# A change to a kernel

A Trainium2 kernel in Tile for eight cores. Each change is traced through the code before it is run; then its result is given, and at the end why.

## The inputs

From the reference program:

~~~python
kernel_name = 'mk_prb_d2_jaxref_r8_1bbb47'
~~~

The reference program's inputs, by name, type and shape, before any split over the cores:

~~~text
L0_attn_x: bfloat16 [2, 1024, 256]
L0_attn_Wq: bfloat16 [256, 256]
L0_attn_bq: bfloat16 [256]
L0_attn_Wk: bfloat16 [256, 64]
L0_attn_bk: bfloat16 [64]
L0_attn_Wv: bfloat16 [256, 64]
L0_attn_bv: bfloat16 [64]
L0_attn_Wo: bfloat16 [256, 256]
L0_attn_bo: bfloat16 [256]
L0_ffn_w_gating: bfloat16 [2, 256, 1024]
L0_ffn_w_linear: bfloat16 [1024, 256]
L1_attn_wq: bfloat16 [256, 256]
L1_attn_wk: bfloat16 [256, 256]
L1_attn_wv: bfloat16 [256, 256]
L1_attn_wo: bfloat16 [256, 256]
L1_attn_inv_freq: bfloat16 [8]
L1_ffn_w_gate_up: bfloat16 [2048, 256]
L1_ffn_w_proj: bfloat16 [256, 1024]
~~~

## The kernel

This version passes the check below. Parts that the changes do not touch are left out, as marked.

~~~python
import math
import ml_dtypes
import numpy as np
import concourse.bass as bass
from concourse import mybir
BF = mybir.dt.bfloat16
F32 = mybir.dt.float32
I32 = mybir.dt.int32
I16 = mybir.dt.int16
ALU = mybir.AluOpType
ACTF = mybir.ActivationFunctionType
AX = mybir.AxisListType
ALLC = ("core_a", "core_b", "hbm")
SHIFTROW = -56.0
BIG = 2.0 ** 100
NPAIR = 9
def input_shard_spec():
    return {
        "L0_attn_x": ("core_a", None, None),
        "L0_ffn_w_gating": (None, None, ALLC),
        "L0_ffn_w_linear": (ALLC, None),
        "L1_ffn_w_gate_up": (ALLC, None),
        "L1_ffn_w_proj": (None, ALLC),
        "L1_attn_wq": (ALLC, None),
        "L1_attn_wk": (ALLC, None),
        "L1_attn_wv": (ALLC, None),
        "L1_attn_wo": (ALLC, None),
    }
def _pair_block(j, i):
    return j - i if i <= j else i - j - 1
# ... lines 31 to 46 left out
def kernel(tc, ins, outs):
# ... lines 48 to 55 left out
    slot = np.arange(128) % 8
    onehot = (slot[None, :] == np.arange(8)[:, None]).astype(np.float32)
    msk = np.zeros((128, 706), np.float32)
    for j in range(4):
        msk[32 * j:32 * j + 8, 0:128] = onehot
        msk[32 * j:32 * j + 8, 128:640] = np.tile(-BIG * (1.0 - onehot), (1, 4))
# ... lines 62 to 66 left out
    wo_scr = nc.dram_tensor("wo_scr", [256, 256], BF)
    qkv_scr = [nc.dram_tensor("qkv_scr%d" % w, [256, 256], BF) for w in range(3)]
# ... lines 69 to 72 left out
    def ind(pj, i):
        return (pj * (-1) + (i + 7)) >> 3
    def block(pj, i):
        if i == 0:
            return pj
        if i >= 4:
            return pj * (-1) + (i - 1)
        t = ind(pj, i)
        return (pj + (-i)) + t * (pj * (-2) + (2 * i - 1))
    from contextlib import ExitStack
    with ExitStack() as es:
        sb = es.enter_context(tc.tile_pool(name="sb", bufs=1))
        wk_pool = es.enter_context(tc.tile_pool(name="wk", bufs=2))
        pP = es.enter_context(tc.tile_pool(name="pP", bufs=14))
        ps = es.enter_context(tc.tile_pool(name="ps", bufs=1, space=bass.MemoryType.PSUM))
        ET = mybir.EngineType
        es.enter_context(tc.manual_schedule(engines={ET.PE, ET.Activation, ET.DVE, ET.Pool}))
        def st_tile(shape, dt=F32, name="st"):
            return ps.tile(shape, dt, tag="st", bufs=3, name=name)
        def mm_tile(shape, dt=F32, name="mm"):
            return ps.tile(shape, dt, tag="mm", bufs=1, name=name)
        V = nc.vector
        S = nc.scalar
        G = nc.gpsimd
        PE = nc.tensor
        xs = sb.tile([128, NPAIR, 256], BF, name="xs")
        xin = ins["L0_attn_x"]
        def load_x(eng, pj, i):
            b = block(pj, i)
            if not isinstance(b, int):
                b = b.with_bounds(min_val=0, max_val=7)
            eng.dma_start(out=xs[:, i, :], in_=xin[0, bass.ds(b * 128, 128), :])
        tab = sb.tile([128, NPAIR, 18], F32, name="tab")
        cstt = sb.tile([128, 256], BF, name="cstt")
        wkv = sb.tile([128, 2, 128], BF, name="wkv")
        wq = sb.tile([128, 2, 256], BF, name="wq")
        brow = sb.tile([128, 640], BF, name="brow")
        wo = sb.tile([128, 2, 256], BF, name="wo")
        raw0 = sb.tile([128, 768], BF, name="raw0")
        raw1 = sb.tile([128, 768], BF, name="raw1")
        raw2 = sb.tile([128, 256], BF, name="raw2")
        epst = sb.tile([128, 1], F32, name="epst")
        V.memset(epst[:], 1e-5)
        dum = sb.tile([128, 4], F32, name="dum")
        S.activation(dum[:, 0:1], epst[:], ACTF.Sqrt)
        mhalf = sb.tile([128, 4], F32, name="mhalf")
        kpad = sb.tile([128, NPAIR, 8, 32], BF, name="kpad")
        S.memzero(brow[:])
        S.memzero(kpad[:, 1:8].rearrange("p a b d -> p (a b d)"))
        WQE = nc.gpsimd
# ... lines 123 to 125 left out
        WQE.dma_start(out=wq[:], in_=ins["L0_attn_Wq"].rearrange("(c p) n -> p c n", p=128))
        bias = lambda nm, o, n: nc.sync.dma_start(out=brow[0:1, o:o + n], in_=ins[nm][:].unsqueeze(0))
        load_x(nc.sync, pid_s, 0)
        load_x(nc.scalar, pid_a, 8)
# ... lines 130 to 141 left out
        G.dma_start(out=raw0[:, 512:768], in_=ins["L0_ffn_w_linear"][:, :])
# ... lines 143 to 148 left out
        nc.sync.dma_start(out=wo[:], in_=ins["L0_attn_Wo"].rearrange("(c p) n -> p c n", p=128))
        nc.sync.dma_start(out=brow[0:1, 384:640], in_=ins["L0_attn_bo"][:].unsqueeze(0))
        mskt = sb.tile([128, 706], BF, name="mskt")
        nc.sync.dma_start(out=mskt[:], in_=msk_d[:, :])
        ident = cstt[:, 0:128]
        tri = cstt[:, 128:256]
        ones = sb.tile([128, 128], BF, name="ones")
        V.memset(ones[:], 0.0)
        V.memset(ones[0:1, :], 1.0)
        zrow = sb.tile([1, 128], BF, name="zrow")
        V.memset(zrow[:], 0.0)
        onec = sb.tile([128, 1], BF, name="onec")
        V.memset(onec[:], 1.0)
        qpad = sb.tile([128, 2, 8, 4, 32], BF, name="qpad")
# ... lines 163 to 168 left out
        mv = sb.tile([128, NPAIR, 2], F32, name="mv")
        rstd = sb.tile([128, NPAIR], F32, name="rstd")
        nmr = sb.tile([128, NPAIR], F32, name="nmr")
        xn = sb.tile([128, NPAIR, 256], BF, name="xn")
        xnT = sb.tile([128, NPAIR, 2, 128], BF, name="xnT")
        qT = sb.tile([128, 2, 2, 4, 128], BF, name="qT")
        kT = sb.tile([128, NPAIR, 2, 128], BF, name="kT")
        vab = sb.tile([128, NPAIR, 8, 18], BF, name="vab")
        qsel = sb.tile([128, 3, 2, 4, 128], BF, name="qsel")
        mA = tab[:, :, 16:17]
        mB = tab[:, :, 17:18]
        def stats(t):
            st6 = wk_pool.tile([128, 6], F32, tag="st6", bufs=4, name="st6")
            V.bn_stats(st6[:], xs[:, t, :])
            V.bn_aggr(mv[:, t, :], st6[:])
        def pool_rsqrt(dst, var, n, add):
            a = wk_pool.tile([128, n], F32, tag="nwa", name="nwa")
            G.tensor_scalar(out=a[:], in0=var, scalar1=1.0, scalar2=add, op0=ALU.mult, op1=ALU.add)
            G.tensor_tensor(out=dst, in0=a[:], in1=mhalf[:, 0:n], op=ALU.pow)
        def xnorm(eng, t, dst=None):
            eng.tensor_scalar(out=xn[:, t, :] if dst is None else dst, in0=xs[:, t, :], scalar1=mv[:, t, 0:1], scalar2=rstd[:, t:t + 1], op0=ALU.subtract, op1=ALU.mult)
        def swap_rope(src, tabs, dst, shape, tagp):
            t1 = wk_pool.tile([128] + shape, F32, tag=tagp + "1", name="t1")
            t2 = wk_pool.tile([128] + shape, F32, tag=tagp + "2", name="t2")
            V.tensor_tensor(out=t1[:], in0=src, in1=tabs(0, 8, 1), op=ALU.mult)
            ix = (slice(None),) * len(shape)
            for e in range(2):
                V.tensor_tensor(out=t2[ix + (slice(e, None, 2),)], in0=src[ix + (slice(1 - e, None, 2),)], in1=tabs(8 + e, 16, 2), op=ALU.mult)
            V.tensor_tensor(out=dst, in0=t1[:], in1=t2[:], op=ALU.add)
        def kv_mm(pk, a, t):
            for kc in range(2):
                PE.matmul(pk[:, a, 0:128], lhsT=xnT[:, t, kc, :], rhs=wkv[:, kc, :], start=(kc == 0), stop=False)
            PE.matmul(pk[:, a, 0:128], lhsT=ones[:], rhs=brow[:, 0:128], start=False, stop=True)
        def sl(t0, T, step):
            return slice(t0, t0 + (T - 1) * step + 1, step)
        def k_side(pk, t0, T, step):
            ts = sl(t0, T, step)
            kv = pk[:, 0:T, 0:64].rearrange("p t (h d) -> p t h d", d=8)
            swap_rope(kv, lambda a, b, st: tab[:, ts, a:b:st].unsqueeze(2).to_broadcast([128, T, 8, (b - a + st - 1) // st]), kpad[:, ts, :, 0:8], [T, 8, 8], "rk%d" % T)
        def v_side(pk, t0, T, step, halves):
            ts = sl(t0, T, step)
            vv = pk[:, 0:T, 64:128].rearrange("p t (h d) -> p t h d", d=8)
            if "A" in halves:
                V.tensor_tensor(out=vab[:, ts, :, 0:8], in0=vv, in1=mA[:, ts].unsqueeze(2).to_broadcast([128, T, 8, 8]), op=ALU.mult)
            if "B" in halves:
                V.tensor_tensor(out=vab[:, ts, :, 9:17], in0=vv, in1=mB[:, ts].unsqueeze(2).to_broadcast([128, T, 8, 8]), op=ALU.mult)
        def k_tr(ptk, a, t):
            for s in range(2):
                PE.transpose(ptk[:, a, s, :], kpad[:, t, 4 * s:4 * s + 4, :].rearrange("p j d -> p (j d)"), ident)
        pay0 = sb.tile([128, 768], BF, name="pay0")
        pay1 = sb.tile([128, 1024], BF, name="pay1")
        gat0 = sb.tile([128, 8, 768], BF, name="gat0")
        gat1 = sb.tile([128, 8, 1024], BF, name="gat1")
        def weights0_a():
            e = sb.tile([128, 768], BF, name="w8e")
            V.tensor_scalar(out=e[:].bitcast(I16), in0=raw0[:].bitcast(I16), scalar1=0x7F80, scalar2=None, op0=ALU.bitwise_and)
            V.tensor_scalar(out=e[:], in0=e[:], scalar1=float(2.0 ** -6), scalar2=1.5 * 2.0 ** 4, op0=ALU.max, op1=ALU.mult)
            w0[0] = e
        def weights0_b():
            e = w0[0]
            t = sb.tile([128, 768], BF, name="w8t")
            G.tensor_tensor(out=t[:], in0=raw0[:], in1=e[:], op=ALU.add)
            rs67()
            G.tensor_tensor(out=pay0[:], in0=t[:], in1=e[:], op=ALU.subtract)
            G.tensor_scalar(out=pay0[:, 512:768], in0=pay0[:, 512:768], scalar1=0.5, scalar2=1.0, op0=ALU.mult, op1=ALU.mult)
        own = (0, 8)
        for t in own:
            stats(t)
            S.activation(rstd[:, t:t + 1], mv[:, t, 1:2], ACTF.Sqrt, bias=epst[:])
        pt2 = mm_tile([128, 2, 2, 128], BF, name="pt2")
        for a, t in enumerate(own):
            V.reciprocal(rstd[:, t:t + 1], rstd[:, t:t + 1])
# ... lines 241 to 243 left out
        V.tensor_copy(out=xnT[:, 0], in_=pt2[:, 0])
        S.copy(out=xnT[:, 8], in_=pt2[:, 1])
        S.activation(dum[:, 1:2], epst[:], ACTF.Exp)
        stats(4)
        stats(5)
        pool_rsqrt(rstd[:, 4:6], mv[:, 4:6, 1], 2, 1e-5)
        xnorm(G, 4)
        xnorm(G, 5)
        G.tensor_copy(out=vab[:, :, :, 8], in_=mA.to_broadcast([128, NPAIR, 8]))
        G.tensor_copy(out=vab[:, :, :, 17], in_=mB.to_broadcast([128, NPAIR, 8]))
        ffi = []
        xf = wk_pool.tile([128, 2, 256], F32, tag="xf", bufs=1, name="xf")
# ... lines 256 to 258 left out
        bqp = brow[:, 128:384].rearrange("p (s j g d) -> p s g j d", s=2, j=4, g=4)
        pa = [st_tile([128, 2, 512], F32, name="pa%d" % c) for c in range(2)]
        def q_mm(c):
            for s in range(2):
                o = pa[c][:, 1, 128 * s:128 * s + 128].rearrange("p (g j d) -> p g j d", g=4, j=4)
                for kc in range(2):
                    PE.matmul(o, lhsT=xnT[:, own[c], kc, :], rhs=wqp[:, kc, s], start=(kc == 0), stop=False)
                PE.matmul(o, lhsT=ones[:], rhs=bqp[:, s], start=False, stop=True)
        def kv_own(c):
            for kc in range(2):
                PE.matmul(pa[c][:, 0, 0:128], lhsT=xnT[:, own[c], kc, :], rhs=wkv[:, kc, :], start=(kc == 0), stop=False)
            PE.matmul(pa[c][:, 0, 0:128], lhsT=ones[:], rhs=brow[:, 0:128], start=False, stop=True)
        def q_rope(c, s0, n):
            swap_rope(pa[c][:, 1, 128 * s0:128 * s0 + 128 * n].rearrange("p (x d) -> p x d", d=8), lambda a, b, st: tab[:, own[c], a:b:st].unsqueeze(1).to_broadcast([128, 16 * n, (b - a + st - 1) // st]),
                      qpad[:, c, 4 * s0:4 * s0 + 4 * n, :, 0:8].rearrange("p x j d -> p (x j) d"), [16 * n, 8], "rq%d" % n)
        def k_own(c):
            kv = pa[c][:, 0, 0:64].rearrange("p (h d) -> p h d", d=8)
            swap_rope(kv, lambda x, y, st: tab[:, own[c], x:y:st].unsqueeze(1).to_broadcast([128, 8, (y - x + st - 1) // st]), kpad[:, own[c], :, 0:8], [8, 8], "rko")
        def v_own(c):
            V.tensor_tensor(out=vab[:, own[c], :, 9 * c:9 * c + 8], in0=pa[c][:, 0, 64:128].rearrange("p (h d) -> p h d", d=8), in1=(mB if c else mA)[:, own[c]].unsqueeze(1).to_broadcast([128, 8, 8]), op=ALU.mult)
        def q_tr(ptq, c, s0, n):
            for x in range(4 * s0, 4 * s0 + 4 * n):
                PE.transpose(ptq[:, x, :], qpad[:, c, x].rearrange("p j d -> p (j d)"), ident)
# ... lines 282 to 287 left out
        ptk0 = ps.tile([128, 2, 128], BF, tag="acc", name="ptk0")
        k_tr(ptk0[:].unsqueeze(1), 0, 0)
        q_rope(0, 0, 1)
        ptq0 = mm_tile([128, 8, 128], BF, name="ptq0")
        q_tr(ptq0, 0, 0, 1)
        S.copy(out=kT[:, 0], in_=ptk0[:])
# ... lines 294 to 296 left out
        def own8a():
            q_tr(ptq0, 0, 1, 1)
            k_own(1)
            ptk8 = ps.tile([128, 2, 128], BF, tag="acc", name="ptk8")
            k_tr(ptk8[:].unsqueeze(1), 0, 8)
            q_rope(1, 0, 2)
            v_own(1)
            V.tensor_copy(out=qT[:, 0, 1], in_=ptq0[:, 4:8])
            V.tensor_copy(out=kT[:, 8], in_=ptk8[:])
            weights0_a()
            stats(6)
            stats(7)
        def own8b():
            ptq1 = mm_tile([128, 8, 128], BF, name="ptq1")
            q_tr(ptq1, 1, 0, 2)
            V.tensor_copy(out=qT[:, 1].rearrange("p s g n -> p (s g) n"), in_=ptq1[:])
        def rs67():
            pool_rsqrt(rstd[:, 6:8], mv[:, 6:8, 1], 2, 1e-5)
        def xn67():
            for t in (6, 7):
                xnorm(V, t)
        def q_select():
            for i in (1, 2, 3):
                ci = ind(pid_v, i).with_bounds(min_val=0, max_val=1)
                V.tensor_copy(out=qsel[:, i - 1].rearrange("p s g n -> p (s g n)"), in_=qT[:, bass.ds(ci, 1)].rearrange("p c s g n -> p (c s g n)"))
        oN = sb.tile([128, 2, 256], BF, name="oN")
        oT = sb.tile([128, 2, 256], BF, name="oT")
        last_pair = 3
        accs = {}
        def s_exp(m, s, i):
            sps = [st_tile([128, 2, 512], name="sp") for _ in range(2)]
            for j in range(4):
                if i == 0:
# ... lines 330 to 336 left out
            for jj in range(2):
                P = pP.tile([128, 2, 4, 128], BF, tag="P", name="P")
                S.activation(P[:].rearrange("p a g n -> p (a g n)"), sps[jj][:].rearrange("p a n -> p (a n)"), ACTF.Exp, scale=1.0 / math.sqrt(8.0))
                Ps.append(P)
            return Ps
        def mask(P, eng):
            eng.tensor_tensor(out=P[:].rearrange("p a g n -> p (a g) n"), in0=P[:].rearrange("p a g n -> p (a g) n"), in1=tri.unsqueeze(1).to_broadcast([128, 8, 128]), op=ALU.mult)
        def acc_init(s):
            accs[s] = ps.tile([128, 16, 18], F32, tag="acc", name="acc%d" % s)
            PE.matmul(accs[s][:].rearrange("p a b -> p (a b)"), lhsT=zrow[:], rhs=brow[0:1, 0:288], start=True, stop=False, skip_group_check=True)
        def pv(s, i, jj, P):
            lo, hi = (0, 9) if i == 0 else ((9, 18) if i >= 4 else (0, 18))
            for a in range(2):
                j = jj * 2 + a
                for g in range(4):
                    PE.matmul(accs[s][:, j * 4 + g, lo:hi], lhsT=P[:, a, g, :], rhs=vab[:, i, s * 4 + j, lo:hi], start=False, stop=(i == last_pair), skip_group_check=True)
        yo = [sb.tile([128, 256 + 4 * c], BF, name="yo%d" % c) for c in range(2)]
        def in_range(rec, n, k):
            t = wk_pool.tile([128, 32], F32, tag="okt", name="okt")
            V.tensor_scalar(out=t[:, 0:n], in0=rec, scalar1=1e-30, scalar2=None, op0=ALU.is_ge)
            V.scalar_tensor_tensor(out=t[:, 0:n], in0=rec, scalar=1e30, in1=t[:, 0:n], op0=ALU.is_le, op1=ALU.mult)
            V.tensor_reduce(out=yo[1][:, 256 + k:257 + k], in_=t[:, 0:n], axis=AX.X, op=ALU.min)
        recs = {}
        def attn_out(s):
            av = accs[s][:].rearrange("p h (c e) -> p h c e", c=2)
            rec = wk_pool.tile([128, 16, 2], F32, tag="rec", name="rec")
            recs[s] = rec
            V.reciprocal(rec[:], av[:, :, :, 8])
            for c in range(2):
                V.tensor_tensor(out=oN[:, c, 128 * s:128 * s + 128].rearrange("p (h d) -> p h d", d=8), in0=av[:, :, c, 0:8], in1=rec[:, :, c:c + 1].to_broadcast([128, 16, 8]), op=ALU.mult)
        def attn_tr(s, tile_fn):
            pto = tile_fn([128, 2, 128], BF, name="pto")
            for c in range(2):
                PE.transpose(pto[:, c, :], oN[:, c, 128 * s:128 * s + 128], ident)
            V.tensor_copy(out=oT[:, s, :], in_=pto[:].rearrange("p c n -> p (c n)"))
        ob = {}
        def o_tile(t0, shape, dt, name):
            if t0 == 4:
                return ps.tile(shape, dt, tag="acc", name=name)
            return mm_tile(shape, dt, name=name)
        def others_tr(t0, T):
            p = o_tile(t0, [128, T, 2, 128], BF, "pt2b")
            for a in range(T):
                for c in range(2):
                    PE.transpose(p[:, a, c, :], xn[:, t0 + a, c * 128:(c + 1) * 128], ident)
            ob[t0] = p
        def others_ev(t0, T):
            V.tensor_copy(out=xnT[:, t0:t0 + T], in_=ob[t0][:])
        def others_mm(t0, T):
            pk = o_tile(t0, [128, T, 128], F32, "pk")
            ob[t0] = pk
            for a in range(T):
                kv_mm(pk, a, t0 + a)
        def others_rope(t0, T):
            k_side(ob[t0], t0, T, 1)
            v_side(ob[t0], t0, T, 1, "AB" if t0 < 4 else "B")
        def others_kt(t0, T):
            ptk = o_tile(t0, [128, T, 2, 128], BF, "ptk")
            for a in range(T):
                k_tr(ptk, a, t0 + a)
            ob[t0] = ptk
        def others_ke(t0, T):
            V.tensor_copy(out=kT[:, t0:t0 + T], in_=ob[t0][:])
        def rs123():
            pool_rsqrt(rstd[:, 1:4], mv[:, 1:4, 1], 3, 1e-5)
        def others_xn():
            for t in (1, 2, 3):
                xnorm(V, t)
        hold = []
        def weights1():
            w3 = raw1[:].rearrange("p (g n) -> p g n", n=64)
            sc = sb.tile([128, 12], F32, name="sc")
            V.tensor_reduce(out=sc[:], in_=w3, axis=AX.X, op=ALU.add, apply_absolute_value=True)
            scb = sb.tile([128, 12], BF, name="scb")
            V.tensor_scalar(out=scb[:], in0=sc[:], scalar1=1.0 / 64.0, scalar2=1e-8, op0=ALU.mult, op1=ALU.max)
            hold.append(scb)
            rsc = sb.tile([128, 12], F32, name="rsc")
            V.reciprocal(rsc[:], scb[:])
            hold.append(rsc)
        def weights1_w():
            w3 = raw1[:].rearrange("p (g n) -> p g n", n=64)
            rsc = hold.pop()
            wn = sb.tile([128, 12, 64], F32, name="wn")
            G.tensor_tensor(out=wn[:], in0=w3, in1=rsc[:].unsqueeze(2).to_broadcast([128, 12, 64]), op=ALU.mult)
            hold.append(wn)
        def weights1_b():
            wn, scb = hold[1], hold[0]
            wa = sb.tile([128, 12, 64], BF, name="wa")
            wb = sb.tile([128, 12, 64], BF, name="wb")
            V.tensor_scalar(out=wa[:], in0=wn[:], scalar1=0.501953125, scalar2=None, op0=ALU.is_gt)
            V.tensor_scalar(out=wb[:], in0=wn[:], scalar1=-0.501953125, scalar2=None, op0=ALU.is_lt)
            G.tensor_tensor(out=wa[:], in0=wa[:], in1=wb[:], op=ALU.subtract)
            what = sb.tile([128, 12, 64], BF, name="what")
            G.tensor_tensor(out=what[:], in0=wa[:], in1=scb[:].unsqueeze(2).to_broadcast([128, 12, 64]), op=ALU.mult)
            hold.append(what)
        def weights1_t():
            whf = hold[2][:].rearrange("p g n -> p (g n)")
            pt = mm_tile([128, 8, 128], BF, name="pt")
            for hb in range(2):
                for kc in range(2):
                    PE.transpose(pt[:, hb * 2 + kc, :], whf[:, hb * 256 + kc * 128:hb * 256 + kc * 128 + 128], ident)
            for dc in range(2):
                PE.transpose(pt[:, 4 + dc, :], whf[:, 512 + dc * 128:512 + dc * 128 + 128], ident)
            for kc in range(2):
                PE.transpose(pt[:, 6 + kc, :], raw2[:, kc * 128:kc * 128 + 128], ident)
            V.tensor_copy(out=pay1[:], in_=pt[:].rearrange("p a b -> p (a b)"))
        def gather0():
            with tc.collective(replica_groups=[list(range(8))], shared_outs=[gat0[:]], sems=1) as cc:
                (ra,) = cc.sems
                ia = cc.remote_dma_broadcast_einops(gat0[:], pay0[:], remote_sem=ra, repeat="R p f -> S p R f")
                cc.wait_inc(ra, ia, acquire=[gat0[:]])
        def gather1():
            with tc.collective(replica_groups=[list(range(8))], shared_outs=[gat1[:]], sems=1) as cc:
                (rb,) = cc.sems
                ib = cc.remote_dma_broadcast_einops(gat1[:], pay1[:], remote_sem=rb, repeat="R p f -> S p R f")
                cc.wait_inc(rb, ib, acquire=[gat1[:]])
        wg = gat0[:, :, 0:512].rearrange("p r (g c n) -> p r g c n", g=2, c=2)
        wlin = gat0[:, :, 512:768]
        wgu = gat1[:, :, 0:512].rearrange("p r (h c n) -> p r h c n", h=2, c=2)
        wpr = gat1[:, :, 512:768]
        wat = gat1[:, :, 768:1024].rearrange("p r (c w n) -> p r c w n", c=2, w=4)
        wat2 = sb.tile([128, 2, 4, 256], BF, name="wat2")
        woT = sb.tile([128, 8, 256], BF, name="woT")
        def l1_weights():
            for kc in range(2):
                G.tensor_copy(out=wat2[:, kc].rearrange("p w (r n) -> p w r n", r=8), in_=wat[:, :, kc].rearrange("p r w n -> p w r n"))
            nc.sync.dma_start(out=wo_scr[:, :].rearrange("(c p) n -> p c n", p=128), in_=wat2[:, :, 3, :])
            for j in range(4):
                nc.sync.dma_start(out=woT[32 * j:32 * j + 32], in_=wo_scr[:, :].rearrange("(h p) o -> p h o", p=32))
        xq = sb.tile([128, 2, 256], BF, name="xq")
        xqT = sb.tile([128, 2, 256], BF, name="xqT")
        actq = sb.tile([128, 8, 256], BF, name="actq")
        def ffn0_in_e():
            e = wk_pool.tile([128, 2, 256], F32, tag="xe", bufs=1, name="xe")
            V.tensor_scalar(out=e[:].bitcast(I32), in0=xf[:].bitcast(I32), scalar1=0x7F800000, scalar2=None, op0=ALU.bitwise_and)
            V.tensor_scalar(out=e[:], in0=e[:], scalar1=2.0 ** -6, scalar2=1.5 * 2.0 ** 20, op0=ALU.max, op1=ALU.mult)
            ffi.append(e)
        def ffn0_in_g():
            e = ffi[0]
            G.tensor_tensor(out=xf[:], in0=xf[:], in1=e[:], op=ALU.add)
            G.tensor_tensor(out=xq[:], in0=xf[:], in1=e[:], op=ALU.subtract)
        def ffn0_in_t():
            ptx = mm_tile([128, 2, 2, 128], BF, name="ptx")
            for c in range(2):
                for kc in range(2):
                    PE.transpose(ptx[:, kc, c, :], xq[:, c, kc * 128:(kc + 1) * 128], ident)
            V.tensor_copy(out=xqT[:], in_=ptx[:].rearrange("p k c n -> p k (c n)"))
        gu0 = {}
        def ffn0_mm(h2, gu):
            pg = mm_tile([128, 2, 256], F32, name="pg")
            for a in range(2):
                hb = h2 * 2 + a
                for kc in range(2):
                    PE.matmul(pg[:, a, :], lhsT=wg[:, hb, gu, kc, :], rhs=xqT[:, kc, :], start=(kc == 0), stop=(kc == 1))
            dst = wk_pool.tile([128, 2, 256], BF, tag="gu%d" % gu, name="gu")
            gu0[(h2, gu)] = dst
            V.tensor_copy(out=dst[:], in_=pg[:])
        def ffn0_tanh(h2):
            gb = gu0[(h2, 0)]
            w1 = wk_pool.tile([128, 2, 256], BF, tag="w1", name="w1")
            G.tensor_tensor(out=w1[:], in0=gb[:], in1=gb[:], op=ALU.mult)
            G.tensor_scalar(out=w1[:], in0=w1[:], scalar1=0.044715, scalar2=1.0, op0=ALU.mult, op1=ALU.add)
            G.tensor_tensor(out=w1[:], in0=w1[:], in1=gb[:], op=ALU.mult)
            gu0[(h2, 3)] = w1
        def ffn0_tanh2(h2):
            th = wk_pool.tile([128, 2, 256], F32, tag="th", name="th")
            S.activation(th[:], gu0[(h2, 3)][:], ACTF.Tanh, scale=math.sqrt(2.0 / math.pi))
            gu0[(h2, 2)] = th
        def ffn0_act(h2):
            gb, ub, th = (gu0[(h2, x)] for x in range(3))
            g2 = wk_pool.tile([128, 2, 256], BF, tag="g2", name="g2")
            V.scalar_tensor_tensor(out=g2[:], in0=th[:], scalar=1.0, in1=gb[:], op0=ALU.add, op1=ALU.mult)
            V.tensor_tensor(out=g2[:], in0=g2[:], in1=ub[:], op=ALU.mult)
            e = wk_pool.tile([128, 512], BF, tag="a8e", name="e")
            gf = g2[:].rearrange("p a n -> p (a n)")
            V.tensor_scalar(out=e[:].bitcast(I16), in0=gf.bitcast(I16), scalar1=0x7F80, scalar2=None, op0=ALU.bitwise_and)
            V.tensor_scalar(out=e[:], in0=e[:], scalar1=2.0 ** -5, scalar2=1.5 * 2.0 ** 4, op0=ALU.max, op1=ALU.mult)
            gu0[(h2, 4)] = (gf, e)
        def ffn0_act_b(h2):
            gf, e = gu0[(h2, 4)]
            t = wk_pool.tile([128, 512], BF, tag="a8t", name="t")
            V.tensor_tensor(out=t[:], in0=gf, in1=e[:], op=ALU.add)
            V.tensor_tensor(out=actq[:, 2 * h2:2 * h2 + 2, :].rearrange("p a n -> p (a n)"), in0=t[:], in1=e[:], op=ALU.subtract)
        xw = {}
        def px_w(h2):
            if h2 == 0:
                xw[0] = mm_tile([128, 2, 256], F32, name="px")
            px = xw[0]
            for c in range(2):
                for hb in (2 * h2, 2 * h2 + 1):
                    PE.matmul(px[:, c, :], lhsT=actq[:, hb, c * 128:(c + 1) * 128], rhs=wlin[:, hb, :], start=(hb == 0 and c == 0), stop=False, skip_group_check=True)
        def px_o(s):
            px = xw[0]
            for c in range(2):
                PE.matmul(px[:, c, :], lhsT=oT[:, s, c * 128:(c + 1) * 128], rhs=wo[:, s, :], start=False, stop=(s == 1), skip_group_check=True)
                if s == 0:
                    PE.matmul(px[:, c, :], lhsT=ones[:], rhs=brow[:, 384:640], start=False, stop=False, skip_group_check=True)
                    PE.matmul(px[:, c, :], lhsT=ident, rhs=xs[:, 8 * c, :], start=False, stop=False, skip_group_check=True)
        dg = {}
        dgpv = lambda m, jj: pv(seq[m][0], seq[m][1], jj, dg[m][jj])
        hooks = {
            0: [own8a, weights0_b],
            1: [own8b, lambda: others_tr(4, 2), gather0, lambda: others_ev(4, 2), xn67],
            2: [lambda: others_mm(4, 2), lambda: others_rope(4, 2), lambda: others_tr(6, 2), lambda: others_ev(6, 2), ffn0_in_e],
            3: [lambda: others_kt(4, 2), lambda: others_mm(6, 2), lambda: others_ke(4, 2), lambda: mask(dg[0][0], G), lambda: others_rope(6, 2), lambda: mask(dg[0][1], V)],
            4: [lambda: acc_init(0), lambda: others_kt(6, 2), lambda: others_ke(6, 2), lambda: stats(1), lambda: stats(2), lambda: stats(3), rs123],
            5: [lambda: dgpv(0, 0), lambda: dgpv(0, 1), ffn0_in_g, others_xn, lambda: mask(dg[2][1], V), lambda: mask(dg[2][0], G)],
            6: [lambda: others_tr(1, 3), lambda: others_ev(1, 3), q_select],
            7: [lambda: dgpv(2, 1), lambda: others_mm(1, 3), lambda: others_rope(1, 3), lambda: mask(dg[1][0], G)],
            8: [lambda: dgpv(2, 0), lambda: others_kt(1, 3), lambda: others_ke(1, 3), ffn0_in_t],
            9: [lambda: ffn0_mm(0, 0), lambda: ffn0_tanh(0), weights1],
            10: [lambda: ffn0_mm(0, 1), lambda: mask(dg[1][1], V), weights1_w],
            11: [lambda: ffn0_mm(1, 0), lambda: ffn0_tanh2(0), lambda: mask(dg[3][0], V), lambda: ffn0_tanh(1)],
            12: [lambda: ffn0_mm(1, 1), lambda: ffn0_act(0), weights1_b],
            13: [lambda: attn_out(0), lambda: ffn0_mm(2, 0), lambda: ffn0_act_b(0), lambda: ffn0_tanh2(1), lambda: ffn0_tanh(2)],
            14: [lambda: acc_init(1), lambda: dgpv(1, 0), lambda: ffn0_mm(2, 1), lambda: ffn0_act(1), lambda: mask(dg[3][1], V)],
            15: [lambda: dgpv(1, 1), lambda: ffn0_mm(3, 0), lambda: ffn0_act_b(1), lambda: ffn0_tanh2(2), lambda: ffn0_tanh(3), lambda: in_range(recs[0][:].rearrange("p h c -> p (h c)"), 32, 0)],
            16: [lambda: dgpv(3, 0), lambda: ffn0_mm(3, 1), lambda: ffn0_act(2), weights1_t, gather1],
            17: [lambda: dgpv(3, 1), lambda: attn_tr(0, mm_tile), lambda: ffn0_tanh2(3), lambda: ffn0_act_b(2), lambda: px_w(0), lambda: ffn0_act(3), l1_weights, lambda: px_w(1), lambda: ffn0_act_b(3)],
        }
        pre = {}
        seq = [(0, 0), (1, 0), (0, 8), (1, 8), (0, 4), (0, 5), (0, 6), (0, 7), (1, 4), (1, 5), (0, 1), (0, 2), (0, 3), (1, 6), (1, 7), (1, 1), (1, 2), (1, 3)]
        pend = []
        for m, (s, i) in enumerate(seq):
            for fn in pre.get(m, ()):
                fn()
            Ps = s_exp(m, s, i)
            if m < 4:
                dg[m] = Ps
            else:
                pend += [(s, i, jj, Ps[jj]) for jj in range(2)]
            n = 0
            while n < 4:
                due = [p for p in pend if p[0] in accs and p[3] not in Ps]
                if not due:
                    break
                p = due[0]
                pend.remove(p)
                pv(*p)
                n += 1
            for fn in hooks.get(m, ()):
                fn()
        S.activation(dum[:, 2:3], epst[:], ACTF.Sqrt)
        for p in pend:
            pv(*p)
        attn_out(1)
        px_w(2)
        px_o(0)
        px_w(3)
        attn_tr(1, st_tile)
        px_o(1)
        cache = {}
        def T(shape, dt, name):
            if name not in cache:
                cache[name] = sb.tile(shape, dt, name=name)
            return cache[name]
        def post(slow):
            px = xw[0]
            x1 = T([128, 2, 256], F32, "x1")
            mv1 = T([128, 2, 2], F32, "mv1")
            sts = [wk_pool.tile([128, 6], F32, tag="st6", bufs=4, name="st6b") for _ in range(2)]
            for c in range(2):
                V.bn_stats(sts[c][:], px[:, c, :])
            for c in range(2):
                V.bn_aggr(mv1[:, c, :], sts[c][:])
            rs1 = T([128, 2], F32, "rs1")
            S.activation(rs1[:], mv1[:, :, 1], ACTF.Sqrt, bias=epst[:])
            S.copy(out=x1[:], in_=px[:])
            S.activation(dum[:, 3:4], epst[:], ACTF.Exp)
            V.reciprocal(rs1[:], rs1[:])
            xb = T([128, 2, 256], BF, "xb")
            pt3 = ps.tile([128, 2, 2, 128], BF, tag="acc", name="pt3")
            for c in range(2):
                V.tensor_scalar(out=xb[:, c, :], in0=px[:, c, :], scalar1=mv1[:, c, 0:1], scalar2=rs1[:, c:c + 1], op0=ALU.subtract, op1=ALU.mult)
                for kc in range(2):
                    PE.transpose(pt3[:, kc, c, :], xb[:, c, kc * 128:(kc + 1) * 128], ident)
            xbT = T([128, 2, 256], BF, "xbT")
            V.tensor_copy(out=xbT[:], in_=pt3[:].rearrange("p k c n -> p k (c n)"))
            q2 = T([128, 3, 16, 64], BF, "q2")
            qkvT = [T([128, 2, 256], BF, "qkvT%d" % w) for w in range(3)]
            xbp = xbT[:].rearrange("p k (c j i a) -> p k (j i) c a", c=2, j=4, i=8)
            def qkv1(w, weng):
                pw = st_tile([128, 2, 256], F32, name="pwv")
                for b in range(2):
                    for kc in range(2):
                        PE.matmul(pw[:, b, :].rearrange("p (x c a) -> p x c a", c=2, a=4), lhsT=wat2[:, kc, w, 128 * b:128 * b + 128], rhs=xbp[:, kc], start=(kc == 0), stop=(kc == 1))
                if w == 1:
                    S.copy(out=qkvT[w][:], in_=pw[:])
                else:
                    V.tensor_copy(out=qkvT[w][:], in_=pw[:])
                weng.dma_start(out=qkv_scr[w].rearrange("(b p) t -> p b t", p=128), in_=qkvT[w][:])
            def q2_read(eng, w, j):
                eng.dma_start(out=q2[32 * j:32 * j + 16, w], in_=qkv_scr[w][:, 64 * j:64 * j + 64].rearrange("(h d) t -> d h t", d=16))
            vg = T([128, 32, 17], BF, "vg")
            V.memset(vg[:, :, 16:17], 1.0)
            if not slow:
                in_range(recs[1][:].rearrange("p h c -> p (h c)"), 32, 1)
            par = T([128, 2], F32, "par")
            V.tensor_copy(out=par[:], in_=mskt[:, 704:706])
            hT = T([128, 8, 256], BF, "hT")
            h2T = T([128, 8, 256], BF, "h2T")
            def ffn1(b):
                pg = mm_tile([128, 2, 256], F32, name="pg1") if b % 2 else ps.tile([128, 2, 256], F32, tag="acc", name="pg1")
                for gu in range(2):
                    for kc in range(2):
                        PE.matmul(pg[:, gu, :], lhsT=wgu[:, gu * 4 + b // 2, b % 2, kc, :], rhs=xbT[:, kc, :], start=(kc == 0), stop=(kc == 1))
                th = wk_pool.tile([128, 256], F32, tag="th", name="th1")
                S.activation(th[:], pg[:, 0], ACTF.Tanh, scale=0.5)
                gg = wk_pool.tile([128, 256], F32, tag="xf", bufs=1, name="gg1")
                V.scalar_tensor_tensor(out=gg[:], in0=th[:], scalar=1.0, in1=pg[:, 0], op0=ALU.add, op1=ALU.mult)
                V.tensor_tensor(out=hT[:, b, :], in0=gg[:], in1=pg[:, 1], op=ALU.mult)
                G.tensor_tensor(out=h2T[:, b, :], in0=hT[:, b, :], in1=hT[:, b, :], op=ALU.mult)
            def lane(w, j, a, rows):
                return q2[32 * j:32 * j + rows, w].rearrange("p h t -> p (h t)")[:, a::8]
            P1 = {}
            def s1(c):
                tiles = [st_tile([128, 2, 4, 128], name="sp1") for _ in range(2)]
                for j in range(4):
                    PE.matmul(tiles[j // 2][:, j % 2].rearrange("p a n -> p (a n)"), lhsT=mskt[32 * j:32 * j + 8, 0:128], rhs=mskt[32 * j:32 * j + 8, 128:640], start=True, stop=False, skip_group_check=True)
                for a4 in range(4):
                    for j in range(4):
                        PE.matmul(tiles[j // 2][:, j % 2, a4, :], lhsT=lane(1, j, c * 4 + a4, 16), rhs=lane(0, j, c * 4 + a4, 16), start=False, stop=True, skip_group_check=True)
                P1[c] = []
                for jp in range(2):
                    P = pP.tile([128, 8, 128], BF, tag="P", name="P1")
                    S.activation(P[:], tiles[jp][:].rearrange("p a b n -> p (a b) n"), ACTF.Exp, scale=0.25)
                    P1[c].append(P)
            def s1_slow(c):
                tiles = [st_tile([128, 2, 4, 128], name="sp1") for _ in range(2)]
                for j in range(4):
                    PE.matmul(tiles[j // 2][:, j % 2].rearrange("p a n -> p (a n)"), lhsT=mskt[32 * j:32 * j + 8, 0:128], rhs=mskt[32 * j:32 * j + 8, 128:640], start=True, stop=False, skip_group_check=True)
# ... lines 668 to 671 left out
                for jp in range(2):
                    Pq = pP.tile([128, 8, 128], BF, tag="P", name="Pq")
                    for jj in range(2):
                        mx = wk_pool.tile([128, 4], F32, tag="mx1", name="mx1")
                        V.tensor_reduce(out=mx[:], in_=tiles[jp][:, jj], axis=AX.X, op=ALU.max)
                        sm = wk_pool.tile([128, 4, 128], F32, tag="th", name="sm1")
                        V.tensor_tensor(out=sm[:], in0=tiles[jp][:, jj], in1=mx[:].unsqueeze(2).to_broadcast([128, 4, 128]), op=ALU.subtract)
                        S.activation(Pq[:, 4 * jj:4 * jj + 4], sm[:], ACTF.Exp, scale=0.25)
                    pq = mm_tile([128, 8, 128], BF, name="pq")
                    for x in range(8):
                        PE.transpose(pq[:, x, :], Pq[:, x, :], ident)
                    P = pP.tile([128, 8, 128], BF, tag="P", name="P1")
                    V.tensor_copy(out=P[:], in_=pq[:])
                    P1[c].append(P)
            def v_tr():
                pvst = st_tile([128, 2, 512], F32, name="pv01")
                pvs = [pvst[:, 0, 0:128], pvst[:, 1, 0:128], mm_tile([128, 128], F32, name="pv2")[:], ps.tile([128, 128], F32, tag="acc", name="pv3")[:]]
                for g in range(32):
                    j, a = g % 4, g // 4
                    PE.matmul(pvs[j][:, 16 * a:16 * a + 16], lhsT=lane(2, j, a, 16), rhs=ident[32 * j:32 * j + 16, 32 * j:32 * j + 16], start=True, stop=True)
                for j in range(4):
                    V.tensor_copy(out=vg[:, 8 * j:8 * j + 8, 0:16], in_=pvs[j].rearrange("p (a d) -> p a d", d=16))
# ... lines 694 to 700 left out
            def pv1(c):
                po = st_tile([128, 16, 17], F32, name="po")
                for x in range(16):
                    PE.matmul(po[:, x, :], lhsT=P1[c][x // 8][:, x % 8, :], rhs=vg[:, (x // 4) * 8 + c * 4 + x % 4, :], start=True, stop=True)
                r2 = wk_pool.tile([128, 16, 1], F32, tag="r2", name="r2")
                V.reciprocal(r2[:], po[:, :, 16:17])
                if not slow:
                    rng.append((c, r2))
                ob = wk_pool.tile([128, 16, 32], BF, tag="ob", name="ob")
                for e in range(2):
                    V.scalar_tensor_tensor(out=ob[:, :, 16 * e:16 * e + 16], in0=po[:, :, 0:16], scalar=par[:, e:e + 1], in1=r2[:].to_broadcast([128, 16, 16]), op0=ALU.mult, op1=ALU.mult)
                obs[c] = ob
            def tr1(c):
                po2 = st_tile([128, 4, 64], F32, name="po2")
                for x in range(16):
                    j, a = x // 4, x % 4
                    PE.matmul(po2[32 * j:32 * j + 32, a, :], lhsT=obs[c][:, x, :], rhs=mskt[:, 640:704], start=True, stop=True)
                S.copy(out=o2T[c][:].rearrange("p h i a -> p a h i"), in_=po2[:].rearrange("p a (h i) -> p a h i", i=8))
            def ffn1_out(c):
                pf = mm_tile([128, 256], F32, name="pf")
                for b in range(8):
                    PE.matmul(pf[:], lhsT=hT[:, b, c * 128:(c + 1) * 128], rhs=wpr[:, b, :], start=(b == 0), stop=(b == 7))
                V.scalar_tensor_tensor(out=xf1[:, c, :], in0=pf[:], scalar=rr[:, c:c + 1], in1=x1[:, c, :], op0=ALU.mult, op1=ALU.add)
            def ffn1_norm():
                prr = ps.tile([128, 2], F32, tag="acc", name="prr")
                for c in range(2):
                    for b in range(8):
                        PE.matmul(prr[:, c:c + 1], lhsT=h2T[:, b, c * 128:(c + 1) * 128], rhs=onec[:], start=(b == 0), stop=(b == 7))
                V.tensor_scalar(out=rv[:], in0=prr[:], scalar1=1.0 / 1024.0, scalar2=4.0 * eps, op0=ALU.mult, op1=ALU.add)
                G.tensor_tensor(out=rr[:], in0=rv[:], in1=mhalf[:, 0:2], op=ALU.pow)
            def wo1(c):
                pws = st_tile([128, 256], F32, name="pw2")
                for h in range(8):
                    for j in range(4):
                        PE.matmul(pws[32 * j:32 * j + 32, :], lhsT=o2T[c][32 * j:32 * j + 32, h].rearrange("p i a -> p (i a)"), rhs=woT[32 * j:32 * j + 32, h, :], start=(h == 0), stop=(h == 7), skip_group_check=True)
                V.tensor_tensor(out=yo[c][:, 0:256], in0=pws[:], in1=xf1[:, c, :], op=ALU.add)
            def out1(c):
                n = 256 + 4 * c
                ev = T([128, 8, n], BF, "every%d" % c)
                with tc.collective(replica_groups=[list(range(8))], shared_outs=[ev[:]], sems=1) as cc:
                    inc = cc.remote_dma_broadcast_einops(ev[:], yo[c][:], remote_sem=cc.sems[0], repeat="R p f -> S p R f")
                    cc.wait_inc(cc.sems[0], inc, acquire=[ev[:]])
                for b in range(2):
                    e4 = ev[:, 4 * b:4 * b + 4, 0:256]
                    (nc.sync, nc.scalar if c else nc.sync)[b].dma_start(out=out[b, 512 * c:512 * c + 512, :].rearrange("(j p) n -> p j n", p=128), in_=e4[:, ::-1, :] if c else e4)
# ... lines 746 to 768 left out
            for c, r2 in rng:
                in_range(r2[:].rearrange("p h c -> p (h c)"), 16, 2 + c)
            ffn1_out(1)
            wo1(1)
# ... lines 773 to 775 left out
        pfl = ps.tile([1, 8, 4], F32, tag="acc", name="pfl")
        PE.matmul(pfl[:], lhsT=onec[:], rhs=flags, start=True, stop=True)
        tot = sb.tile([1, 1], F32, name="tot")
        V.tensor_reduce(out=tot[:], in_=pfl[:].rearrange("p a b -> p (a b)"), axis=AX.X, op=ALU.add)
        bad = sb.tile([1, 1], I32, name="bad")
        V.tensor_scalar(out=bad[:], in0=tot[:], scalar1=8.0 * 128.0 * 4.0 - 0.5, scalar2=None, op0=ALU.is_lt)
        bad_r = nc.values_load(bad[0:1, 0:1], min_val=0, max_val=1)
        def attn0_slow():
            wf = hold[1][:].rearrange("p g n -> p (g n)")
            rm = [wf[:, 0:128].rearrange("p (x j i) -> p x j i", x=8, j=4), wf[:, 128:384].rearrange("p (x j i) -> p x j i", x=8, j=4)]
            mx = wf[:, 384:416]
            pen = [wf[:, 448:452], wf[:, 452:460]]
            neg = wf[:, 512:640]
            ptm = mm_tile([128, 128], BF, name="ptm")
            PE.transpose(ptm[:], tri, ident)
            V.tensor_scalar(out=neg, in0=ptm[:], scalar1=1.0, scalar2=BIG, op0=ALU.subtract, op1=ALU.mult)
            V.tensor_scalar(out=pen[0], in0=tab[:, 0:4, 16], scalar1=1.0, scalar2=BIG, op0=ALU.subtract, op1=ALU.mult)
            V.tensor_scalar(out=pen[1], in0=tab[:, 1:9, 17], scalar1=1.0, scalar2=BIG, op0=ALU.subtract, op1=ALU.mult)
            for c in range(2):
                for i0 in ((0,), (1, 5))[c]:
                    for x in range(8):
                        sps = [st_tile([128, 2, 512], name="spm") for _ in range(2)]
                        for j in range(4):
                            PE.matmul(sps[j // 2][:, j % 2, :], lhsT=qT[32 * j:32 * j + 8, c, x // 4, x % 4, :], rhs=kT[32 * j:32 * j + 8, i0:i0 + 4, x // 4, :], start=True, stop=True)
                        for jj in range(2):
                            if i0 != 1:
                                o = 0 if c == 0 else 384
                                V.tensor_tensor(out=sps[jj][:, :, o:o + 128], in0=sps[jj][:, :, o:o + 128], in1=neg.unsqueeze(1).to_broadcast([128, 2, 128]), op=ALU.add)
                            V.tensor_reduce(out=rm[c][:, x, 2 * jj:2 * jj + 2, (0 if i0 != 5 else 4):(4 if i0 != 5 else 8)], in_=sps[jj][:].rearrange("p a (i k) -> p a i k", k=128), axis=AX.X, op=ALU.max)
                r = rm[c].rearrange("p x j i -> p (x j) i")
                V.tensor_tensor(out=r, in0=r, in1=pen[c].unsqueeze(1).to_broadcast([128, 32, 4 + 4 * c]), op=ALU.add)
                V.tensor_reduce(out=mx, in_=r, axis=AX.X, op=ALU.max)
                V.tensor_scalar(out=qpad[:, c, :, :, 8], in0=mx.rearrange("p (x j) -> p x j", j=4), scalar1=-1.0, scalar2=None, op0=ALU.mult)
                ptq = mm_tile([128, 8, 128], BF, name="ptqs")
                q_tr(ptq, c, 0, 2)
                V.tensor_copy(out=qT[:, c].rearrange("p s g n -> p (s g) n"), in_=ptq[:])
            q_select()
            for s in range(2):
                acc_init(s)
                for i in (0, 8, 4, 5, 6, 7, 1, 2, 3):
                    for jj, P in enumerate(s_exp(0, s, i)):
                        V.tensor_scalar(out=P[:], in0=P[:], scalar1=1e30, scalar2=None, op0=ALU.min)
                        if i in (0, 8):
                            mask(P, V)
                        pv(s, i, jj, P)
                attn_out(s)
                attn_tr(s, st_tile)
            for h2 in range(4):
                px_w(h2)
            for s in range(2):
                px_o(s)
# ... lines 827 to 830 left out
~~~

## The check

Each version is built for the chip and then run in the instruction-level simulator with its race detector on. The run must end, and the outputs must be finite and agree with the reference within bounds. A version can fail by a data race, a semaphore race, a deadlock, NaN or inf, wrong values, a read of memory that it has not written, or a refusal by the build. The simulator fills memory that was never written with NaN and refuses most reads of bytes that still belong to an earlier tile. Tile gives a tile its slot at its first write; tiles of one tag take their slots in the order in which the code first writes them, while other ready work may be reordered; a deadlock over slots is found when the kernel is built.

## Change 1, to the kernel above

~~~diff
--- before.py
+++ after.py
@@ -420,17 +420,19 @@
             G.tensor_tensor(out=wn[:], in0=w3, in1=rsc[:].unsqueeze(2).to_broadcast([128, 12, 64]), op=ALU.mult)
             hold.append(wn)
         def weights1_b():
-            wn, scb = hold[1], hold[0]
+            wn = hold[1]
             wa = sb.tile([128, 12, 64], BF, name="wa")
             wb = sb.tile([128, 12, 64], BF, name="wb")
             V.tensor_scalar(out=wa[:], in0=wn[:], scalar1=0.501953125, scalar2=None, op0=ALU.is_gt)
             V.tensor_scalar(out=wb[:], in0=wn[:], scalar1=-0.501953125, scalar2=None, op0=ALU.is_lt)
             G.tensor_tensor(out=wa[:], in0=wa[:], in1=wb[:], op=ALU.subtract)
+            hold.append(wa)
+        def weights1_c():
             what = sb.tile([128, 12, 64], BF, name="what")
-            G.tensor_tensor(out=what[:], in0=wa[:], in1=scb[:].unsqueeze(2).to_broadcast([128, 12, 64]), op=ALU.mult)
+            G.tensor_tensor(out=what[:], in0=hold[2][:], in1=hold[0][:].unsqueeze(2).to_broadcast([128, 12, 64]), op=ALU.mult)
             hold.append(what)
         def weights1_t():
-            whf = hold[2][:].rearrange("p g n -> p (g n)")
+            whf = hold[3][:].rearrange("p g n -> p (g n)")
             pt = mm_tile([128, 8, 128], BF, name="pt")
             for hb in range(2):
                 for kc in range(2):
@@ -520,7 +522,7 @@
         xw = {}
         def px_w(h2):
             if h2 == 0:
-                xw[0] = mm_tile([128, 2, 256], F32, name="px")
+                xw[0] = st_tile([128, 2, 256], F32, name="px")
             px = xw[0]
             for c in range(2):
                 for hb in (2 * h2, 2 * h2 + 1):
@@ -537,22 +539,22 @@
         hooks = {
             0: [own8a, weights0_b],
             1: [own8b, lambda: others_tr(4, 2), gather0, lambda: others_ev(4, 2), xn67],
-            2: [lambda: others_mm(4, 2), lambda: others_rope(4, 2), lambda: others_tr(6, 2), lambda: others_ev(6, 2), ffn0_in_e],
-            3: [lambda: others_kt(4, 2), lambda: others_mm(6, 2), lambda: others_ke(4, 2), lambda: mask(dg[0][0], G), lambda: others_rope(6, 2), lambda: mask(dg[0][1], V)],
-            4: [lambda: acc_init(0), lambda: others_kt(6, 2), lambda: others_ke(6, 2), lambda: stats(1), lambda: stats(2), lambda: stats(3), rs123],
-            5: [lambda: dgpv(0, 0), lambda: dgpv(0, 1), ffn0_in_g, others_xn, lambda: mask(dg[2][1], V), lambda: mask(dg[2][0], G)],
-            6: [lambda: others_tr(1, 3), lambda: others_ev(1, 3), q_select],
-            7: [lambda: dgpv(2, 1), lambda: others_mm(1, 3), lambda: others_rope(1, 3), lambda: mask(dg[1][0], G)],
-            8: [lambda: dgpv(2, 0), lambda: others_kt(1, 3), lambda: others_ke(1, 3), ffn0_in_t],
-            9: [lambda: ffn0_mm(0, 0), lambda: ffn0_tanh(0), weights1],
-            10: [lambda: ffn0_mm(0, 1), lambda: mask(dg[1][1], V), weights1_w],
-            11: [lambda: ffn0_mm(1, 0), lambda: ffn0_tanh2(0), lambda: mask(dg[3][0], V), lambda: ffn0_tanh(1)],
-            12: [lambda: ffn0_mm(1, 1), lambda: ffn0_act(0), weights1_b],
-            13: [lambda: attn_out(0), lambda: ffn0_mm(2, 0), lambda: ffn0_act_b(0), lambda: ffn0_tanh2(1), lambda: ffn0_tanh(2)],
-            14: [lambda: acc_init(1), lambda: dgpv(1, 0), lambda: ffn0_mm(2, 1), lambda: ffn0_act(1), lambda: mask(dg[3][1], V)],
-            15: [lambda: dgpv(1, 1), lambda: ffn0_mm(3, 0), lambda: ffn0_act_b(1), lambda: ffn0_tanh2(2), lambda: ffn0_tanh(3), lambda: in_range(recs[0][:].rearrange("p h c -> p (h c)"), 32, 0)],
-            16: [lambda: dgpv(3, 0), lambda: ffn0_mm(3, 1), lambda: ffn0_act(2), weights1_t, gather1],
-            17: [lambda: dgpv(3, 1), lambda: attn_tr(0, mm_tile), lambda: ffn0_tanh2(3), lambda: ffn0_act_b(2), lambda: px_w(0), lambda: ffn0_act(3), l1_weights, lambda: px_w(1), lambda: ffn0_act_b(3)],
+            2: [lambda: others_mm(4, 2), lambda: others_rope(4, 2), lambda: others_tr(6, 2), lambda: others_ev(6, 2), ffn0_in_e, ffn0_in_g],
+            3: [lambda: others_kt(4, 2), lambda: others_mm(6, 2), lambda: others_ke(4, 2), lambda: others_rope(6, 2)],
+            4: [lambda: acc_init(0), lambda: others_kt(6, 2), lambda: stats(1), lambda: others_ke(6, 2), lambda: stats(2), lambda: stats(3), rs123],
+            5: [ffn0_in_t, lambda: mask(dg[0][0], V), lambda: mask(dg[0][1], V), others_xn, lambda: mask(dg[2][0], G)],
+            6: [lambda: dgpv(0, 0), lambda: dgpv(0, 1), lambda: others_tr(1, 3), lambda: others_ev(1, 3), q_select, lambda: mask(dg[1][0], G)],
+            7: [lambda: others_mm(1, 3), lambda: others_rope(1, 3), lambda: mask(dg[2][1], V), lambda: mask(dg[1][1], G)],
+            8: [lambda: dgpv(2, 0), lambda: others_kt(1, 3), lambda: others_ke(1, 3), lambda: dgpv(2, 1), weights1, weights1_w],
+            9: [lambda: ffn0_mm(0, 0), lambda: ffn0_tanh(0)],
+            10: [lambda: ffn0_mm(0, 1), weights1_b],
+            11: [lambda: ffn0_mm(1, 0), lambda: ffn0_tanh2(0), lambda: ffn0_tanh(1)],
+            12: [lambda: ffn0_mm(1, 1), lambda: mask(dg[3][0], V), weights1_c],
+            13: [lambda: attn_out(0), lambda: ffn0_mm(2, 0), lambda: ffn0_act(0), lambda: ffn0_tanh2(1), lambda: ffn0_tanh(2)],
+            14: [lambda: acc_init(1), lambda: dgpv(1, 0), lambda: ffn0_mm(3, 0), lambda: ffn0_act_b(0), lambda: ffn0_tanh(3), lambda: mask(dg[3][1], V)],
+            15: [lambda: dgpv(1, 1), lambda: ffn0_mm(2, 1), lambda: ffn0_act(1), lambda: ffn0_tanh2(2), lambda: in_range(recs[0][:].rearrange("p h c -> p (h c)"), 32, 0)],
+            16: [lambda: dgpv(3, 0), lambda: ffn0_mm(3, 1), lambda: ffn0_act_b(1), lambda: ffn0_act(2), lambda: ffn0_tanh2(3)],
+            17: [weights1_t, gather1, lambda: dgpv(3, 1), lambda: px_w(0), lambda: px_w(1), lambda: attn_tr(0, mm_tile), lambda: ffn0_act_b(2), lambda: ffn0_act(3), lambda: ffn0_act_b(3), l1_weights],
         }
         pre = {}
         seq = [(0, 0), (1, 0), (0, 8), (1, 8), (0, 4), (0, 5), (0, 6), (0, 7), (1, 4), (1, 5), (0, 1), (0, 2), (0, 3), (1, 6), (1, 7), (1, 1), (1, 2), (1, 3)]
~~~

### Trace

1. The diff, hunk by hunk.
   - `weights1_b` now ends with `hold.append(wa)`. A new `weights1_c` writes `what` from `hold[2]` and `hold[0]`. `weights1_t` reads `hold[3]`. These touch SBUF tiles `wa`, `what`, `scb`.
   - `px_w`: `px` moves from tag "mm" (bufs 1) to tag "st" (bufs 3).
   - `hooks` 2 to 17 are reordered. This touches tags "mm", "acc", "P", "gu0", "gu1", "w1", "th", "g2", "a8e" and "a8t", and the order of work on PE, DVE, Activation and Pool.

2. The `hold` list.
   - `weights1` appends `scb` then `rsc`. `weights1_w`, next in hook 8, pops `rsc` and appends `wn`, giving [scb, wn].
   - `weights1_b` in hook 10 gives [scb, wn, wa]. `weights1_c` in hook 12 reads index 2 (`wa`) and index 0 (`scb`), then appends `what` at index 3. `weights1_t` in hook 17 reads index 3.
   - `attn0_slow` uses `hold[1]`, still `wn`, as F32 scratch. Every index names the intended tile.

3. Does `px` in tag "st" break the bank budget or the accumulation?
   - An st slot is sized by [128, 2, 512] F32, two banks; three slots are 6 banks, with "mm" 1 and "acc" 1: 8 in total, unchanged.
   - `px` is [128, 2, 256] F32 = 2048 bytes, one bank. The only `start=True` is `hb == 0 and c == 0`. By the Trainium skill's PSUM page this clears the bank's bits, so the c=1 half overwrites on its first matmul.
   - `px_w(0)` follows the score tiles of m=17, whose exps precede it. `attn_tr(1, st_tile)` takes another of the three slots while `px` lives. In `post`, the reads of `px` come before `qkv1` is even defined, so later st tiles find its slot released. This closes.

4. Tag "mm", one slot.
   - Hook 2 fills `pt2b` for t0=6 and evacuates it; hook 3 fills `pk`, read by `others_rope(6, 2)`; hook 4 fills `ptk`, read by `others_ke(6, 2)`.
   - `ffn0_in_t` is now first in hook 5, after that read. The t0=1 tiles follow in hooks 6 to 8, then one `pg` per hook, each copied at once. Hook 17 has `pt`, copied to `pay1`, then `pto`.
   - Each reader stands before the next first write.

5. Tag "acc", one slot. `others_ke(4, 2)` in hook 3 precedes `acc_init(0)` in hook 4. `attn_out(0)` in hook 13 precedes `acc_init(1)` in hook 14. The contribution with `stop`, i=3, comes after both diagonal pairs: for s=0, `dgpv` in hooks 6 and 8 precedes m=13's loop; for s=1, hooks 14 to 17 precede the final `for p in pend`.

6. Masks. dg[0] both halves are in hook 5, used in hook 6. dg[2][0] is in hook 5 and dg[2][1] in hook 7, used in hook 8. dg[1] is in hooks 6 and 7, used in 14 and 15. dg[3] is in hooks 12 and 14, used in 16 and 17. Each half is masked exactly once, before its `pv`.

7. Tag "P", 14 slots. Does the later `dgpv` exhaust them?
   - m=0..3 hold 8, m=4 makes 10, m=5 makes 12, then m=4's pair goes, leaving 10. m=6 makes 12 and falls to 10, and hook 6 to 8. m=7 and m=8 each peak at 10; hook 8 leaves 6.
   - m=9 gives 8, m=10 gives 10, m=11 12 then 10, m=12 12 then 10, m=13 12 then 10, m=14 12 then 11. m=15 peaks at 13.
   - The peak of 13 fits.

8. The moved FFN input. `ffn0_in_e` then `ffn0_in_g` in hook 2 writes `xq`; `ffn0_in_t` in hook 5 reads it; `ffn0_mm(0, 0)` in hook 9 reads `xqT`. Every reader follows its writer. The lines that first fill `xf` are left out, but stand before the loop.

9. Tags "gu0" and "gu1". The tile is `dst = wk_pool.tile([128, 2, 256], BF, tag="gu%d" % gu, name="gu")`, with no `bufs` of its own, so the pool's `bufs=2` holds.
   - gu0 tiles are first written by `V.tensor_copy(out=dst[:], in_=pg[:])`, in the order (0,0) hook 9, (1,0) hook 11, (2,0) hook 13, (3,0) hook 14.
   - The last reader of gu0 tile h2 is in `ffn0_act(h2)`: `V.scalar_tensor_tensor(out=g2[:], in0=th[:], scalar=1.0, in1=gb[:], ...)`.
   - Before the change, `ffn0_act(0)` was in hook 12, ahead of `ffn0_mm(2, 0)` in hook 13. `ffn0_act(1)` in hook 14 preceded `ffn0_mm(3, 0)` in hook 15.

10. Who frees a slot for (2,0) now? Hook 13 reads `attn_out(0)`, `ffn0_mm(2, 0)`, `ffn0_act(0)`.
    - At the copy for (2,0), the two slots belong to (0,0) and (1,0). Tile (0,0) is still to be read by `ffn0_act(0)`, which comes after that copy on the same engine, DVE. Tile (1,0) is still to be read by `ffn0_act(1)`, in hook 15.
    - `tc.manual_schedule(engines={ET.PE, ET.Activation, ET.DVE, ET.Pool})` names DVE, so its instructions keep the written order. The copy waits for a release that depends on an instruction behind it.
    - Could another engine free the slot? Only V reads `gb` last; G's `ffn0_tanh` reads do not replace that read. No line closes the suspicion.

11. The same pattern recurs: `ffn0_mm(3, 0)` in hook 14 is the fourth gu0 tile and needs (1,0), whose last reader `ffn0_act(1)` is in hook 15, also on DVE. So even a swap inside hook 13 would leave the second cycle.

12. The remaining tags, briefly.
    - gu1: (2,1) in hook 15 needs (0,1), read in hook 13; (3,1) in hook 16 needs (1,1), read in hook 15. Both are in order.
    - w1: `ffn0_tanh(2)` follows `ffn0_tanh2(0)`; `ffn0_tanh(3)` follows `ffn0_tanh2(1)`.
    - th: `ffn0_tanh2(2)` in hook 15 follows `ffn0_act(0)`; `ffn0_tanh2(3)` in hook 16 follows `ffn0_act(1)`.
    - g2, a8e: `ffn0_act(2)` in hook 16 follows `ffn0_act_b(0)` of hook 14; `ffn0_act(3)` follows `ffn0_act_b(1)`.
    - `px_w(0)` and `px_w(1)` read `actq` blocks 0 to 3, written in hooks 14 and 16.

13. Weighing. The one fault met is the gu0 slot cycle: in written DVE order, a third tile of a two-slot tag is filled before either earlier tile has had its last read, and again for the fourth. Being a slot cycle, it would be found while the kernel is built, before any value is computed. The remaining doubt is whether the manual schedule might let `ffn0_act(0)` overtake the copy. The forecast is a deadlock.

Verdict before the run: it deadlocks (chance of passing: 6 in 100).

### Result

The version deadlocked.

~~~text
concourse.bass_interp.DeadlockException: Deadlock detected!
Tile gu_810 (needed by I-811, InstTensorCopy from kernel.py::495) is waiting for a slot of tag 'gu0' of pool 'wk' (bufs=2); all of that tag's slots are held by gu_672, gu_731.
Tile pg_844 (needed by I-845, InstMatmult from kernel.py::492) is waiting for a slot of tag 'mm' of pool 'ps' (bufs=1); all of that tag's slots are held by pg_805.
If the tiles on a line above must be live at the same time, raise bufs= for their tag or give some of them another tag.
Core 0, ins I-813, InstTensorScalarPtr from kernel.py::510 deadlocked waiting for instruction I-811, InstTensorCopy from kernel.py::495 to start in instruction I-813
Core 0, ins I-814, InstTensorTensor from kernel.py::511 deadlocked waiting for instruction I-813, InstTensorScalarPtr from kernel.py::510 to complete in instruction I-814
Core 0, ins I-816, InstTensorScalarPtr from kernel.py::514 deadlocked waiting for instruction I-814, InstTensorTensor from kernel.py::511 to complete in instruction I-816
Core 0, ins I-817, InstTensorScalarPtr from kernel.py::515 deadlocked waiting for instruction I-816, InstTensorScalarPtr from kernel.py::514 to complete in instruction I-817
Core 0, ins I-821, InstTensorTensor from kernel.py::499 deadlocked waiting for instruction I-811, InstTensorCopy from kernel.py::495 to complete in instruction I-821
Core 0, ins I-822, InstTensorScalarPtr from kernel.py::500 deadlocked waiting for instruction I-821, InstTensorTensor from kernel.py::499 to complete in instruction I-822
Core 0, ins I-823, InstTensorTensor from kernel.py::501 deadlocked waiting for instruction I-822, InstTensorScalarPtr from kernel.py::500 to complete in instruction I-823
Core 0, ins I-823, InstTensorTensor from kernel.py::501 deadlocked waiting for instruction I-811, InstTensorCopy from kernel.py::495 to complete in instruction I-823
[cut]
~~~

## Trying a fix

Steps 10 and 11 found this. gu_672, gu_731 and gu_810 are h2 = 0, 1 and 2; I-811 is the copy, I-813 `ffn0_act(0)`'s read behind it. The message is cut. A repair needs `ffn0_act(0)` and `ffn0_act(1)` before their slots' next copies; reordering adds no SBUF.

~~~diff
--- before.py
+++ after.py
@@ -551,7 +551,7 @@
             11: [lambda: ffn0_mm(1, 0), lambda: ffn0_tanh2(0), lambda: ffn0_tanh(1)],
             12: [lambda: ffn0_mm(1, 1), lambda: mask(dg[3][0], V), weights1_c],
-            13: [lambda: attn_out(0), lambda: ffn0_mm(2, 0), lambda: ffn0_act(0), lambda: ffn0_tanh2(1), lambda: ffn0_tanh(2)],
-            14: [lambda: acc_init(1), lambda: dgpv(1, 0), lambda: ffn0_mm(3, 0), lambda: ffn0_act_b(0), lambda: ffn0_tanh(3), lambda: mask(dg[3][1], V)],
-            15: [lambda: dgpv(1, 1), lambda: ffn0_mm(2, 1), lambda: ffn0_act(1), lambda: ffn0_tanh2(2), lambda: in_range(recs[0][:].rearrange("p h c -> p (h c)"), 32, 0)],
+            13: [lambda: attn_out(0), lambda: ffn0_act(0), lambda: ffn0_mm(2, 0), lambda: ffn0_tanh2(1), lambda: ffn0_tanh(2)],
+            14: [lambda: acc_init(1), lambda: dgpv(1, 0), lambda: ffn0_act(1), lambda: ffn0_mm(3, 0), lambda: ffn0_act_b(0), lambda: ffn0_tanh(3), lambda: mask(dg[3][1], V)],
+            15: [lambda: dgpv(1, 1), lambda: ffn0_mm(2, 1), lambda: ffn0_tanh2(2), lambda: in_range(recs[0][:].rearrange("p h c -> p (h c)"), 32, 0)],
             16: [lambda: dgpv(3, 0), lambda: ffn0_mm(3, 1), lambda: ffn0_act_b(1), lambda: ffn0_act(2), lambda: ffn0_tanh2(3)],
             17: [weights1_t, gather1, lambda: dgpv(3, 1), lambda: px_w(0), lambda: px_w(1), lambda: attn_tr(0, mm_tile), lambda: ffn0_act_b(2), lambda: ffn0_act(3), lambda: ffn0_act_b(3), l1_weights],
~~~

Each third and fourth gu0 copy now follows the last read of the tile whose slot it takes. `ffn0_act(1)` in hook 14 finds its gu1 tile from hook 12 and its `th` from hook 13; g2 and a8e still hold two tiles each. No space is added. What remains is a fault hidden by the deadlock, perhaps around `px` in tag "st" or in left-out lines; the counts of the printed tags close, so a pass is likely. Chance of passing: 88 in 100.

The patched version passed the check.

The pass confirms that both moved reads together remove the deadlock; neither move was tested alone, and the patched version was not run on a chip. It cures the fault. `ffn0_act(1)` returns from hook 15 to hook 14, which gives up part of the change's order. The try's sentence that a repair needs both reads before the copies is too strong: with a third `gu0` slot, the third copy takes the free slot and the fourth takes that of h2 = 0, whose read in hook 13 is already past. That costs 1024 bytes more per partition, or 2048 if `bufs=3` is written plainly on the `dst` line, which also serves `gu1`.

## Why change 1 failed

Rule, from the code and the message: a tile whose tag has no free slot waits for the last use of an older tile. Tag `gu0` inherits `bufs=2`, and `manual_schedule` names `ET.DVE`, so DVE keeps the written order.

Before the change `ffn0_act(0)` stood in hook 12 and `ffn0_act(1)` in hook 14, each ahead of the copy that needed its slot.

On a chip. The build stops while the instructions are being ordered, so no program exists and nothing reaches a chip.

The trace in hindsight. Steps 10 and 11 decided it: the first names the copy, both holders and the DVE read behind it, and the second the next cycle.

Recounted, the peak of 13 in step 7 and the slot orders in step 12 hold. The result settles step 13's doubt: `ffn0_act(0)` does not overtake the copy. The second cycle of step 11 does not show in the printed part of the message, and no run met it alone. The patched version lacks it, since `ffn0_act(1)` now precedes `ffn0_mm(3, 0)` in hook 14.

Step 8 leaned on left-out lines for the first write of `xf`; the patched version's pass shows no fault there.

To carry over. When hooks are reordered under a manual schedule, list for each rotating tag the first write of each new tile and the last read of the tile `bufs` places earlier. If both are on one engine that the schedule names, the read is written later and no other tile of the tag can give up its slot while the write waits, the order deadlocks. It deadlocks too where the two are on different engines but that read depends on the new write through other instructions.
